# A change to a kernel

A Trainium2 kernel in raw Bass. Each change is traced through the code before it is run; then its result is given, and at the end why.

## The kernel

This version passes the check below. Parts that the changes do not touch are left out, as marked.

~~~python
from contextlib import ExitStack
import numpy as np
import concourse.bass as bass
from concourse import mybir
F32 = mybir.dt.float32
F32R = mybir.dt.float32r
BF16 = mybir.dt.bfloat16
I32 = mybir.dt.int32
ALU = mybir.AluOpType
ACT = mybir.ActivationFunctionType
AX = mybir.AxisListType
P = 128
D = 256
KT = D // P
S = 256
QT = S // P
S2 = 120
H = 16
HD = D // H
PAIRS = H // 2
VW = 32
E = 8
# ... lines 23 to 28 left out
class Signal:
    def __init__(self, sem, per, steps):
        self.sem, self.per, self.start, at = sem, per, [], 0
# ... lines 32 to 34 left out
    def at(self, L, n, k=None):
# ... lines 36 to 38 left out
class Chain:
    def __init__(self, eng, sem):
        self.eng, self.sem, self.base, self.k = eng, sem, 0, 0
# ... lines 42 to 47 left out
    def at(self, k=None):
        return self.base * LINKS + (self.k if k is None else k)
    def close(self):
        assert self.k < LINKS
        self.eng.sem_inc(self.sem, LINKS - self.k)
def flamingo_block(nc, io, out, B):
    ctx = ExitStack()
    with ctx:
        def sb(name, shape, dt=F32):
            return ctx.enter_context(nc.sbuf_tensor(name, shape, dt))
        def sem(name):
            return ctx.enter_context(nc.semaphore(name))
# ... lines 60 to 69 left out
        ident = sb("ident", [P, P])
        identb = sb("identb", [P, P], BF16)
        earlier = sb("earlier", [P, E, E])
        ones_col = sb("ones_col", [P, VW])
        zeros = sb("zeros", [P, S])
        neg_half = sb("neg_half", [P, QT])
        gates_in = sb("gates_in", [P, 4])
        tg = sb("tg", [P, 4])
        first_w = ["wq0", "wk0", "wv0", "wo0"]
        later_w = ["uo_f", "wq1", "wk1", "wv1", "wo1"]
        w = {n: sb("w_" + n, [P, KT, D]) for n in first_w + later_w}
        col0 = ["bq0", "bk0", "bf", "bi", "bc", "in_c"]
        col1 = ["bq1", "bk1", "bq2", "bk2"]
        col = {n: sb("col_" + n, [P, KT]) for n in col0 + col1}
        row0 = ["bv0", "bo0"]
        row1 = ["bo_f", "bv1", "bo1", "bv2"]
        row = {n: sb("row_" + n, [P, D]) for n in row0 + row1}
        b_gate = sb("b_gate", [P, E])
        b_exp = sb("b_exp", [3 * 32, D], F32R)
        split_w = ["wf", "uf", "wi", "ui", "wc", "uc", "wo_f"]
        NEXP = KT * E * D
        NSPLIT = max(len(split_w) * KT * D, NEXP + 3 * KT * D + KT * E)
        parts_w = sb("parts_w", [P, 2, NSPLIT], F32R)
# ... lines 93 to 99 left out
        w_exp = split_view(0, KT, E, D)
        for i, n in enumerate(("wq2", "wk2")):
            ws[n] = split_view(NEXP + i * KT * D, KT, D)
        ws["wv2_gate"] = split_view(NEXP + 2 * KT * D, KT, D + E)
# ... lines 104 to 117 left out
        xt1, cell_parts = turned_parts[:, 0], turned_parts[:, 1]
        qhl = sb("qhl", [P, 2, KT, S], F32R)
        khl = sb("khl", [P, 2, KT, S], F32R)
        q_stack = sb("q_stack", [P, 2, PAIRS, S], F32R)
        STACK = 3 * HD * 2
        SHIFTED = STACK + 4
        k_stack = sb("k_stack", [P, 2, 2, PAIRS * S], F32R)
        vx = sb("vx", [P, 2, 2, H, VW])
        mask_i = sb("mask_i", [P, QT, S2], I32)
        mask_ti = sb("mask_ti", [P, S], I32)
# ... lines 128 to 133 stand in the diff
        shift_t = sb("shift_t", [P, 2, S], F32R)
        NPR = 4
        probs = sb("probs", [P, NPR, 2 * S])
        att_t = sb("att_t", [P, 4, S])
        rec = sb("rec", [P, QT, H])
# ... lines 139 to 143 left out
        cell = sb("cell", [P, KT, S])
# ... lines 145 to 147 left out
        by_layer = sb("by_layer", [P, 5, KT * S])
        gf, gi, gc, ca, cb = (by_layer[:, i].rearrange("p (k t) -> p k t", k=KT) for i in range(5))
        probs_g = by_layer[:, 0:NPR]
        acc = [[by_layer[:, 2 * s + a].rearrange("p (t d) -> p t d", t=QT) for a in range(2)] for s in range(2)]
        ebias = by_layer[:, 4].rearrange("p (t d) -> p t d", t=QT)
        acc_tile = [[by_layer[:, 2 * s:2 * s + 2, t * D:(t + 1) * D] for t in range(QT)] for s in range(2)]
        scaled = [y2, att_n]
        lg = sb("lg", [P, QT, E])
        nmx = sb("nmx", [P, QT])
        ge = sb("ge", [P, QT, E])
        gsum = sb("gsum", [P, QT])
        grec = sb("grec", [P, QT])
        cmp1 = sb("cmp1", [P, QT, E, E])
        cmp2 = sb("cmp2", [P, QT, E, E])
        rank = sb("rank", [P, QT, E])
        comb = sb("comb", [P, 2, QT, E])
        comb_hl = sb("comb_hl", [P, QT, 3 * 32], F32R)
# ... lines 165 to 168 left out
        score = bank("score", 2)
        o_ps = bank("o_ps", 2)
        dense = bank("dense", 2)
        NU = [PAIRS, PAIRS, 2 * PAIRS]
# ... lines 173 to 181 stand in the diff
        halved = sem("halved")
        gates_ready = sem("gates_ready")
        layer_done = sem("layer_done")
        cell_final = sem("cell_final")
        cu_ready = sem("cu_ready")
        shift_rows_set = sem("shift_rows_set")
        dve_chain = sem("dve_chain")
        passed = sem("passed")
        x_loaded = signal("x_loaded", 16, 32, 16)
        ctx_loaded = signal("ctx_loaded", 16, 16, 0)
        mask_loaded = signal("mask_loaded", 32, 32, 0)
        prob_loaded = signal("prob_loaded", 0, 16, 0)
        res_loaded = signal("res_loaded", 16, 16, 16)
# ... lines 195 to 207 left out
        mask_k_ready = signal("mask_k_ready", 1, 1, 0)
# ... lines 209 to 255 left out
        bias_split = sem("bias_split")
# ... lines 257 to 262 left out
        KQ = [S2, S2, P]
        KN = [S2, S2, S]
        def tile_of(L, u):
            width = NH[L] // 2
# ... lines 267 to 344 stand in the diff
                sp.dma_start(queries[2 * BOTH:3 * BOTH], q_d[L][n, 0]).then_inc(stack_loaded.sem, 16)
                for par in range(2):
                    for i, part in enumerate((0, 0, 1)):
                        at = BOTH * i + HD * par
                        sp.dma_start(k_stack[at:at + HD, slot, par, 0:PAIRS * KN[L]].bitcast(F32),
                                     k_d[L][n, part, HD * par:HD * (par + 1)]).then_inc(stack_loaded.sem, 16)
            def store_y(L, l):
                sp.wait_ge(y_ready.sem, y_ready.at(L, l))
                sp.dma_start(tokens([x1_d, x3_d, out][L][l]), y[:]).then_inc(y_stored.sem, 16)
            def cross_body(L, slot, m, n, l, r, p):
                if n is not None:
                    for part, ready in ((0, qh_ready), (1, ql_ready)):
                        store_parts(L, n, part, qhl, ready, q_d[L], S)
                    for part, ready in ((0, kh_ready), (1, kl_ready)):
                        store_parts(L, n, part, khl, ready, k_d[L], S2)
# ... lines 360 to 363 left out
                if L == 1 and p is not None:
                    sp.wait_ge(x2_ready.sem, x2_ready.at(1, p))
                    sp.dma_start(tokens(x2_d[p]), x2[:]).then_inc(x2_stored.sem, 16)
                if L == 0 and r is not None:
                    sp.wait_ge(hx_ready.sem, hx_ready.at(0, r))
                    sp.dma_start(tokens(hx_d[r]), hx[:]).then_inc(hx_stored.sem, 16)
            def experts_body(L, slot, m, n, l, r, p):
                if n is not None:
                    for part, ready in ((0, qh_ready), (1, ql_ready)):
                        store_parts(L, n, part, qhl, ready, q_d[L], S)
                if n is not None:
                    for part, ready in ((0, kh_ready), (1, kl_ready)):
                        store_parts(L, n, part, khl, ready, k_d[L], KN[L])
                    load_stacks(L, 1 - slot, n)
                if l is not None:
                    store_y(L, l)
# ... lines 380 to 386 stand in the diff
                if L == 1:
                    sp.wait_ge(x2_stored.sem, x2_stored.at(1, B - 1))
                if L < 2:
# ... lines 390 to 399 stand in the diff
                    pool.sem_inc(passed, 1)
                    pool.dma_start(hx_in[:], tokens(hx_d[p])).then_inc(x_loaded.sem, 16)
                else:
                    pool.wait_ge(xn_ready.sem, xn_ready.at(L, p - 1))
                pool.sem_inc(passed, 1)
                pool.dma_start(x_in[:], tokens([io["x"], x1_d, x3_d][L][p])).then_inc(x_loaded.sem, 16)
            def load_ctx(L, n):
                pool.wait_ge(v_made.sem, v_made.at(L, n - 1))
                pool.sem_inc(passed, 1)
                pool.dma_start(ctx_t[:], io["ctx_t"][n].rearrange("(k p) t -> p k t", p=P)).then_inc(ctx_loaded.sem, 16)
            def load_mask(L, n):
                pool.wait_ge(mask_k_ready.sem, mask_k_ready.at(L, n - 1))
                pool.wait_ge(mask_q_ready.sem, mask_q_ready.at(L, n - 1))
                pool.sem_inc(passed, 1)
                pool.dma_start(mask_i[:], io[f"mask{L}"][n].rearrange("(t p) k -> p t k", p=P))\
                    .then_inc(mask_loaded.sem, 16)
                pool.dma_start(mask_ti[0:S2, :], io[f"mask{L}_t"][n]).then_inc(mask_loaded.sem, 16)
            def recur(r):
                done = recur_done
                pool.wait_ge(gate_ready.sem, gate_ready.at(0, r, 3))
                pool.sem_inc(passed, 1)
                pool.tensor_scalar(by_layer[:, 0:2], by_layer[:, 0:2], 0.5, 0.5, ALU.mult, ALU.add)\
                    .then_inc(done.sem, 1)
                pool.wait_ge(done.sem, done.at(0, r, 1))
                pool.tensor_tensor(ca[:], gf[:], cell[:], ALU.mult).then_inc(done.sem, 1)
                pool.tensor_tensor(cb[:], gi[:], gc[:], ALU.mult).then_inc(done.sem, 1)
                pool.wait_ge(done.sem, done.at(0, r, 3))
                pool.tensor_tensor(cell[:], ca[:], cb[:], ALU.add).then_inc(done.sem, 1)
                pool.wait_ge(done.sem, done.at(0, r, 4))
                pool.sem_inc(passed, 1)
                pool.tensor_copy(cell_parts[:, 0], cell[:]).then_inc(done.sem, 1)
# ... lines 431 to 436 left out
            def gated_previous(p):
                pool.wait_ge(tanh_h.sem, tanh_h.at(1, p))
                pool.sem_inc(passed, 1)
                pool.tensor_scalar(hx_in[:], hx_in[:], tg[:, 2:3], None, ALU.mult).then_inc(gated_h.sem, 1)
            def after_tanh(p):
                pool.wait_ge(x2_stored.sem, x2_stored.at(1, p - 1))
                pool.sem_inc(passed, 1)
                pool.wait_ge(xn_ready.sem, xn_ready.at(1, p - 1))
                pool.sem_inc(passed, 1)
# ... lines 446 to 463 left out
            def rows_mask(L, n):
                pool.wait_ge(mask_loaded.sem, mask_loaded.at(L, n))
                pool.sem_inc(passed, 1)
                pool.wait_ge(tops_made.sem, tops_made.at(L, n - 1))
                pool.sem_inc(passed, 1)
                pool.tensor_scalar(mask_q[:], mask_i[:], MASKED, -MASKED, ALU.mult, ALU.add)\
                    .then_inc(mask_q_ready.sem, 1)
            def keys_mask(L, slot, n):
                pool.wait_ge(mask_loaded.sem, mask_loaded.at(L, n))
                pool.sem_inc(passed, 1)
# ... lines 474 to 477 left out
                pool.sem_inc(passed, 1)
                pool.tensor_scalar(mask_k[0:S2, slot, :], mask_ti[0:S2, :], MASKED, -MASKED, ALU.mult, ALU.add)\
                    .then_inc(mask_k_ready.sem, 1)
            def load_group(slot, n):
                pool.wait_ge(probs_g_ready.sem, probs_g_ready.at(1, n - 2))
                pool.sem_inc(passed, 1)
                pool.dma_start(prob_k[0:S2, slot, :], io["prob_t"][n]).then_inc(prob_loaded.sem, 16)
            def load_residual(L, l):
                pool.wait_ge(y_ready.sem, y_ready.at(L, l - 1))
                pool.sem_inc(passed, 1)
                if L == 1:
                    pool.wait_ge(x2_stored.sem, x2_stored.at(1, l))
                    pool.sem_inc(passed, 1)
                pool.dma_start(x_res[:], tokens([io["x"], x2_d, x3_d][L][l])).then_inc(res_loaded.sem, 16)
            def cell_root(l):
                pool.wait_ge(var1_ready.sem, var1_ready.at(0, l))
                pool.tensor_tensor(rstd1[:], var_eps1[:], neg_half[:], ALU.pow).then_inc(rstd1_ready.sem, 1)
            def spread_root(L, p):
                pool.wait_ge(var_ready.sem, var_ready.at(L, p))
                pool.tensor_tensor(rstd[:], var_eps[:], neg_half[:], ALU.pow).then_inc(rstd_ready.sem, 1)
# ... lines 498 to 546 left out
                    last_experts(slot, m, 2)
                    last_experts(slot, m, 3)
            def body(L, slot, m, n, l, r, p, ahead):
                (first_layer, second_layer, third_layer)[L](slot, m, n, l, r, p, ahead)
# ... lines 551 to 580 stand in the diff
                for k in range(KT):
                    act.activation(part[:, 0, k, 0:N], work[:, bk, k * S:k * S + N], ACT.Identity,
                                   bias=col[f"{b}{L}"][:, k:k + 1]).then_inc(ready.sem, 1)
            def gate(r, g):
                dst, b, s, bk = ((gf, "bf", 0.5, 1), (gi, "bi", 0.5, 0), (gc, "bc", 1.0, 1))[g]
# ... lines 586 to 588 left out
                for k in range(KT):
                    ins = act.activation(dst[:, k, :], dense[:, bk, k * S:(k + 1) * S], ACT.Tanh,
                                         bias=col[b][:, k:k + 1], scale=s)
                ins.then_inc(gate_ready.sem, 1)
            def hidden(r):
                act.wait_ge(hx_made.sem, hx_made.at(0, r))
                act.wait_ge(hx_stored.sem, hx_stored.at(0, r - 1))
                act.activation(hx[:], dense[:, 0, :], ACT.Copy).then_inc(hx_ready.sem, 1)
            def exponential(L, m, u):
                at = probs[0:KQ[L], u % NPR, :]
# ... lines 599 to 608 left out
            def rows_turned(L, n):
                act.wait_ge(xt_made.sem, xt_made.at(L, n))
                act.activation(xt[:], work[:, 0, :], ACT.Copy).then_inc(xt_ready.sem, 1)
            def cell_rows_turned(r):
                act.wait_ge(xt1_made.sem, xt1_made.at(0, r))
                act.activation(xt1[:, 0], dense[:, 0, :], ACT.Copy).then_inc(xt1_ready.sem, 1)
            def previous_tanh(p):
                act.wait_ge(pre_h.sem, pre_h.at(1, p))
                act.activation(hx_in[:], hx_in[:], ACT.Tanh).then_inc(tanh_h.sem, 1)
            def attended_half(L, l, g):
                act.wait_ge(pv_made.sem, pv_made.at(L, l, NH[L] * (g + 1)))
                act.wait_ge(att_made.sem, att_made.at(L, l - 1))
                act.activation(att_t[:, 2 * g:2 * g + 2, :], o_ps[:, g, :], ACT.Copy).then_inc(att_t_ready.sem, 1)
            def shift_half_turned(L, m, g):
                act.wait_ge(shift_t_made.sem, shift_t_made.at(L, m, g + 1))
                act.wait_ge(shift_moved.sem, shift_moved.at(L, m - 1, 16 * (g + 1)))
                act.activation(shift_t[0:H, g, :], work[0:H, 1, 0:S], ACT.Copy).then_inc(shift_t_ready.sem, 1)
            def move_half(L, slot, m, g):
                half = PAIRS // 2
# ... lines 628 to 630 left out
            def turned_back(L, r):
                act.wait_ge(att_n_made.sem, att_n_made.at(L, r))
                act.activation(att_n[:], work[:, 1, :], ACT.Copy).then_inc(att_n_ready.sem, 1)
# ... lines 634 to 706 left out
            def combined_turned(n):
                act.wait_ge(comb_t_made.sem, comb_t_made.at(2, n))
                act.activation(comb_t[:], work[0:3 * 32, 1, 0:S], ACT.Copy).then_inc(comb_t_ready.sem, 1)
            def bias_turned(n):
                act.wait_ge(ebias_made.sem, ebias_made.at(2, n))
                act.wait_ge(exp_summed.sem, exp_summed.at(2, n - 1, 1))
                act.activation(ebias, work[:, 1, :], ACT.Copy).then_inc(ebias_ready.sem, 1)
            def expert_rows_turned(slot, n):
                act.wait_ge(xt_made.sem, xt_made.at(2, n))
                act.wait_ge(exp_made.sem, exp_made.at(2, n - 2))
                act.activation(turned_parts[:, 1 - slot, 0], work[:, 0, :], ACT.Copy).then_inc(xt_ready.sem, 1)
            def expert(slot, m, pair, t):
# ... lines 719 to 726 left out
                for a in range(2):
                    e = 2 * pair + a
                    dst = acc[slot][a][:, t, :] if pair == 0 else scaled[t if pair == 1 else pair % 2][:, a, :]
# ... lines 730 to 778 left out
                    bias_turned(n)
                if m is not None:
                    expert(slot, m, 3, 1)
                    move_half(2, slot, m, 1)
# ... lines 783 to 789 stand in the diff
        def _(dve):
# ... lines 791 to 831 stand in the diff
                    dve.wait_ge(dve_chain, chain.at(ks[t]))
                    dve.sem_inc(passed, 1)
                    last = link(dve.bn_aggr(mean_var[:, t, :], st[:, t, :]))
                dve.wait_ge(dve_chain, chain.at(last))
                return dve.tensor_scalar(var[:], mean_var[:, :, 1], EPS, None, ALU.add)
            def normal(dst, src, mean_var, scale):
                for t in range(QT):
                    ins = dve.tensor_scalar(dst[:, t, :], src[:, t, :], mean_var[:, t, 0:1], scale[:, t:t + 1],
                                            ALU.subtract, ALU.mult)
                return ins
            def low(L, n, made, high, ready, part, bk, b, N):
                dve.wait_ge(high.sem, high.at(L, n))
                for k in range(KT):
                    dve.scalar_tensor_tensor(part[:, 1, k, 0:N], work[:, bk, k * S:k * S + N],
                                             col[f"{b}{L}"][:, k:k + 1], part[:, 0, k, 0:N].bitcast(F32),
                                             ALU.add, ALU.subtract).then_inc(ready.sem, 1)
            def queries_low(L, n):
                low(L, n, q_made, qh_ready, ql_ready, qhl, 1, "bq", S)
            def keys_low(L, n):
                low(L, n, k_made, kh_ready, kl_ready, khl, 0, "bk", KN[L])
            def values(L, slot, n):
                dve.wait_ge(v_made.sem, v_made.at(L, n))
                dve.wait_ge(pv_made.sem, pv_made.at(L, n - 2))
                for t in range(1 if L < 2 else 2):
                    ins = dve.tensor_tensor(
                        vx[0:KQ[L], slot, t, :, 0:HD],
# ... lines 858 to 867 left out
            def shift_half(L, m, g):
                half = slice(PAIRS * g, PAIRS * (g + 1))
# ... lines 870 to 896 left out
            def group(slot, m, u):
# ... lines 898 to 904 left out
                dve.tensor_tensor(probs_g[0:S2, u % NPR, :].rearrange("p (a q) -> p a q", a=2),
                                  probs[0:S2, u % NPR, :].rearrange("p (a q) -> p a q", a=2),
                                  prob_k[0:S2, slot, :].unsqueeze(1).to_broadcast([S2, 2, S]),
                                  ALU.mult).then_inc(probs_g_ready.sem, 1)
# ... lines 909 to 945 left out
            def cell_rows_low(r):
                dve.wait_ge(xt1_ready.sem, xt1_ready.at(0, r))
                dve.tensor_tensor(xt1[:, 1], dense[:, 0, :].rearrange("p (k t) -> p k t", k=KT),
                                  xt1[:, 0].bitcast(F32), ALU.subtract).then_inc(xt1_low.sem, 1)
# ... lines 950 to 1048 left out
            def expert(slot, m, pair):
# ... lines 1050 to 1053 left out
                for a in range(2):
                    e = 2 * pair + a
                    dst = acc[slot][a][:, 0, :]
# ... lines 1057 to 1059 left out
            def layer_output(slot, l):
# ... lines 1061 to 1070 left out
                dve.scalar_tensor_tensor(y[:], a, tg[:, 3:4], x_res[:], ALU.mult, ALU.add).then_inc(y_ready.sem, 1)
            def rows_low(slot, n):
                dve.wait_ge(xt_ready.sem, xt_ready.at(2, n))
                dve.tensor_tensor(turned_parts[:, slot, 1], work[:, 0, :].rearrange("p (k t) -> p k t", k=KT),
                                  turned_parts[:, slot, 0].bitcast(F32), ALU.subtract).then_inc(xt_low.sem, 1)
            def logits(n):
# ... lines 1077 to 1080 left out
                dve.tensor_reduce(nmx[:], lg[:], AX.X, ALU.max, negate=True).then_inc(logits_ready.sem, 1)
            def combine(slot, n):
# ... lines 1083 to 1101 left out
                high = comb_hl[:, :, 0:2 * 32].rearrange("p t (a e) -> p t a e", a=2)[:, :, :, 0:E]
                link(dve.tensor_copy(high, comb[:, slot].unsqueeze(2).to_broadcast([P, QT, 2, E])))
                dve.wait_ge(dve_chain, chain.at())
                dve.tensor_tensor(comb_hl[:, :, 2 * 32:2 * 32 + E], comb[:, slot], comb_hl[:, :, 0:E].bitcast(F32),
                                  ALU.subtract).then_inc(comb_ready.sem, 1)
# ... lines 1107 to 1148 left out
                    expert(slot, m, 3)
                if l is not None:
                    layer_output(1 - slot, l)
            def body(L, slot, m, n, l, r, p, number):
                chain.step(number)
# ... lines 1154 to 1173 stand in the diff
                    dve.tensor_tensor(cu[:], work[:, 0, :].rearrange("p (t d) -> p t d", t=QT),
                                      row["bo_f"][:].unsqueeze(1).to_broadcast([P, QT, D]), ALU.add)\
                        .then_inc(cu_ready, 1)
                    dve.memset(vx[:, :, :, :, HD:HD + 1], 0.0).then_inc(cu_ready, 1)
                    dve.wait_ge(cu_ready, 2)
                if L == 1:
                    dve.memset(vx[:, :, :, :, HD:HD + 1], 1.0).then_inc(cu_ready, 1)
                    dve.wait_ge(cu_ready, 3)
                if L < 2:
# ... lines 1183 to 1190 stand in the diff
                mm(dst, lhs[0], rhs[0], start=start, stop=False)
                mm(dst, lhs[0], rhs[1], start=False, stop=False)
                return mm(dst, lhs[1], rhs[0], start=False, stop=stop)
            def turn(dst, src):
                for t in range(QT):
                    for k in range(KT):
                        ins = pe.transpose(dst[:, k * S + t * P:k * S + (t + 1) * P], src[:, t, k * P:(k + 1) * P],
                                           ident[:])
                return ins
            def features(dst, weight, rhs, N):
                for o in range(KT):
                    for k in range(KT):
                        ins = mm(dst[:, o * S:o * S + N], weight[:, k, o * P:(o + 1) * P], rhs[:, k, 0:N],
                                 start=k == 0, stop=k == KT - 1)
                return ins
            def features3(dst, o, weights, rhs):
                n = len(weights) * KT
                for i in range(n):
                    wt, x, k = weights[i // KT], rhs[i // KT], i % KT
                    ins = mm3(dst[:, o * S:(o + 1) * S], [wt[:, part, k, o * P:(o + 1) * P] for part in range(2)],
                              [x[:, part, k, :] for part in range(2)], start=i == 0, stop=i == n - 1)
                return ins
            def rows(dst, lhs, weight, tiles=QT, M=P):
# ... lines 1214 to 1268 left out
            def tops(L, slot, m, u, l=None):
# ... lines 1270 to 1273 left out
                half = NH[L]
                if u < 2 or u in (half, half + 1) and l is not None:
                    read = clipped if L == 0 else probs_ready
                    pe.wait_ge(read.sem, read.at(L, m - 1, u + half - 1))
# ... lines 1278 to 1326 left out
            def products(L, slot, m, u):
                kq = KQ[L]
                _, kt = unit(L, u)
# ... lines 1330 to 1350 left out
            def second(L, slot, m, u, before):
# ... lines 1352 to 1357 left out
                if i < 2 and before is not None:
                    pe.wait_ge(tops_read.sem, tops_read.at(L, before, u - 1 if g else NU[L] + u - 1))
# ... lines 1360 to 1365 left out
            def turn_attended_tile(L, l, m, t):
# ... lines 1367 to 1383 left out
                dst = work[:, 1, :] if L < 2 else dense[:, t, :]
# ... lines 1385 to 1678 left out
                if n is not None:
                    expert_bias(n)
                if m is not None:
                    products(2, slot, m, 4)
# ... lines 1683 to 1694 stand in the diff
                    pe.wait_ge(v_ready.sem, v_ready.at(0, B - 1))
                    rows(work[:, 0, :], cell, w["uo_f"]).then_inc(cell_final, 1)
                if L < 2:
                    layer_end(pe, L)
def _layout(i):
    c = np.ascontiguousarray
    a = {k: np.asarray(v) for k, v in i.items()}
    z = {"x": a["x"], "ctx_t": c(a["ctx_1024"].transpose(0, 2, 1)),
         "mask0": c(a["mask_Bx1xSxS2_ik1"][:, 0]), "mask0_t": c(a["mask_Bx1xSxS2_ik1"][:, 0].transpose(0, 2, 1)),
         "mask1": a["mask_BxSxS2_ik1"], "mask1_t": c(a["mask_BxSxS2_ik1"].transpose(0, 2, 1)),
         "prob_t": c(a["fside_BxSxS2_0"].transpose(0, 2, 1)), "g_xattn": a["g_xattn"], "g_ffn": a["g_ffn"]}
# ... lines 1706 to 1710 left out
    for s, n in enumerate("qkv"):
# ... lines 1712 to 1716 left out
    z["in_c"] = a["L0_ffn_in_c"]
    z["w_gate"], z["b_gate"] = a["L1_ffn_W_gate"], a["L1_ffn_b_gate"]
    z["w_exp"], z["b_exp"] = a["L1_ffn_W_experts"], a["L1_ffn_b_experts"]
# ... lines 1720 to 1722 left out
    for L in range(3):
# ... lines 1724 to 1728 left out
def kernel(**inputs):
# ... lines 1730 to 1734 left out
    io = {n: nc.dram_tensor("in_" + n, a.shape, mybir.dt.from_np(a.dtype), kind="ExternalInput").ap()
# ... lines 1736 to 1740 left out
~~~

## The check

Each version is built for the chip and then run in the instruction-level simulator with its race detector on. The run must end, and the outputs must be finite and agree with the reference within bounds. A version can fail by a data race, a semaphore race, a deadlock, NaN or inf, wrong values, a read of memory that it has not written, or a refusal by the build. The simulator fills memory that was never written with NaN and refuses most reads of bytes that still belong to an earlier tile.

## Change 1, to the kernel above

~~~diff
--- before.py
+++ after.py
@@ -128,6 +128,7 @@
         mask_q = sb("mask_q", [P, QT, S2], BF16)
         mask_k = sb("mask_k", [P, 2, S], BF16)
         prob_k = sb("prob_k", [P, 2, S])
+        expert_raw = sb("expert_raw", [P, 4 * D])
         top = sb("top", [P, QT, H])
         top2 = sb("top2", [P, QT, H])
         shift_hl = sb("shift_hl", [P, QT, 2 * H], F32R)
@@ -173,9 +174,13 @@
         NH = [n // 2 for n in NU]
         first_in = sem("first_in")
         later_in = sem("later_in")
-        stage_in = [sem("stage0_in"), sem("stage1_in")]
-        stage_used = sem("stage_used")
-        split_done = sem("split_done")
+        rest_in = sem("rest_in")
+        gates_in_raw = [sem("gates0_in"), sem("gates1_in")]
+        bias_in = sem("bias_in")
+        experts_in = sem("experts_in")
+        split_high = sem("split_high")
+        split_low = sem("split_low")
+        stack_zeroed = sem("stack_zeroed")
         const_ready = sem("const_ready")
         zeroed = sem("zeroed")
         ones_cleared = sem("ones_cleared")
@@ -267,78 +272,90 @@
             return u % NH[L] // width, width * (u // NH[L]) + u % width
         def tokens(ap):
             return ap.rearrange("(t p) d -> p t d", p=P)
-        FIRST = [4, 2, 2]
+        FIRST = [4, 8, 2]
         STEPS = B + 4
-        def steps(eng, L, body):
+        def steps(eng, L, body, before={}):
             def step(t, slot):
                 def within(b):
                     return b if not isinstance(b, int) or 0 <= b < B else None
                 body(slot, within(t), within(t + 1), within(t - 1), within(t - 2) if L == 0 else None, within(t + 2),
                      t + L * STEPS + 2)
             for t in range(-2, FIRST[L]):
+                if t in before:
+                    before[t]()
                 step(t, t % 2)
             with eng.Fori(FIRST[L], B - 3, 2) as t:
                 step(t, 0)
                 step(t + 1, 1)
             for t in range(B - 2, B + 2):
+                if t in before:
+                    before[t]()
                 step(t, t % 2)
         def layer_end(eng, L):
             eng.drain().then_inc(layer_done, 1)
             eng.wait_ge(layer_done, 5 * (L + 1))
         def weight(n):
             return io[n].rearrange("(k p) o -> p k o", p=P)
-        first = [(ident[:], io["ident"])]
-        first += [(w[n][:], weight(n)) for n in first_w]
-        first += [(col[n][:], io[n]) for n in col0] + [(row[n][:], io[n].partition_broadcast(P)) for n in row0]
-        first += [(gates_in[:, 0:2], io["g_xattn"].partition_broadcast(P)),
-                  (gates_in[:, 2:4], io["g_ffn"].partition_broadcast(P))]
+        needed = [(ident[:], io["ident"])]
+        needed += [(w[n][:], weight(n)) for n in first_w[:3]]
+        needed += [(col[n][:], io[n]) for n in col0[:2]] + [(row["bv0"][:], io["bv0"].partition_broadcast(P))]
+        rest = [(w["wo0"][:], weight("wo0"))] + [(col[n][:], io[n]) for n in col0[2:]]
+        rest += [(row["bo0"][:], io["bo0"].partition_broadcast(P))]
+        rest += [(gates_in[:, 0:2], io["g_xattn"].partition_broadcast(P)),
+                 (gates_in[:, 2:4], io["g_ffn"].partition_broadcast(P))]
         later = [(w[n][:], weight(n)) for n in later_w]
         later += [(col[n][:], io[n]) for n in col1] + [(row[n][:], io[n].partition_broadcast(P)) for n in row1]
         later += [(b_gate[:], io["b_gate"].partition_broadcast(P)),
                   (earlier[:].rearrange("p a b -> p (a b)"), io["earlier"].partition_broadcast(P))]
-        NREADY = 7
-        stage = [probs[:].rearrange("p a b -> p (a b)"), by_layer[:, 0:4].rearrange("p a b -> p (a b)")]
+        NREADY = 6
         NW = KT * D
-        BIAS = 3 * NW + KT * E
-        def flat(part, at, n):
-            return parts_w[:, part, at:at + n]
-        rounds = [[], [], []]
-        for lo in (0, 4):
-            some = split_w[lo:lo + 4]
-            rounds[0].append(([(i * NW, D, 0, weight(n)) for i, n in enumerate(some)],
-                              (flat(0, lo * NW, len(some) * NW), flat(1, lo * NW, len(some) * NW), len(some) * NW)))
-        for k in range(KT):
-            rounds[2].append(([(0, D, 0, io["w_exp"][:, k * P:(k + 1) * P, :].rearrange("e p o -> p e o"))],
-                              (flat(0, k * E * D, E * D), flat(1, k * E * D, E * D), E * D)))
-        rest = [(i * NW, D, 0, weight(n)) for i, n in enumerate(("wq2", "wk2"))]
-        rest += [(2 * NW, D + E, 0, weight("wv2")), (2 * NW, D + E, D, weight("w_gate"))]
-        rest += [(BIAS, D, 0, io["b_exp"].unsqueeze(1), 32 * i) for i in range(3)]
-        rounds[2].append((rest, (flat(0, NEXP, 3 * NW + KT * E), flat(1, NEXP, 3 * NW + KT * E), 3 * NW + KT * E)))
-        numbered = [(L, r) for L in (0, 2) for r in rounds[L]]
-        loaded = [sum(16 * len(r[0]) for _, r in numbered[i % 2:i + 1:2]) for i in range(len(numbered))]
-        def load_rounds(eng, L, only=None):
-            for i, (of, (loads, _)) in enumerate(numbered):
-                if of != L:
-                    continue
-                if i >= 2:
-                    eng.wait_ge(stage_used, i - 1)
-                for at, pitch, lo, src, *lane in loads:
-                    lanes, chunks, width = src.shape
-                    first_lane = lane[0] if lane else 0
-                    dst = stage[i % 2][first_lane:first_lane + lanes, at:at + chunks * pitch]
-                    dst = dst.rearrange("p (k o) -> p k o", k=chunks)
-                    eng.dma_start(dst[:, :, lo:lo + width], src).then_inc(stage_in[i % 2], 16)
+        gates_raw = [probs[:].rearrange("p a b -> p (a b)"), by_layer[:, 0:3].rearrange("p a b -> p (a b)")]
+        GATE_CHUNKS = [(0, 4 * NW), (4 * NW, 7 * NW)]
+        gate_weights = [(gates_raw[i // 4][:, i % 4 * NW:(i % 4 + 1) * NW].rearrange("p (k o) -> p k o", k=KT), weight(n))
+                        for i, n in enumerate(split_w)]
+        bias_raw = by_layer[:, 4, 0:D]
+        bias_loads = [(bias_raw[32 * i:32 * i + E], io["b_exp"]) for i in range(3)]
+        FEW = 4
+        EXPERT_CHUNKS = [(i * FEW * D, (i + 1) * FEW * D) for i in range(KT * E // FEW)]
+        EXPERT_CHUNKS += [(NEXP, NEXP + 2 * NW), (NEXP + 2 * NW, NSPLIT)]
+        def columns(at, n, pitch):
+            return expert_raw[:, at:at + n * pitch].rearrange("p (k o) -> p k o", k=n)
+        expert_weights = [[(columns(0, FEW, D), io["w_exp"][e:e + FEW, k * P:(k + 1) * P, :].rearrange("e p o -> p e o"))]
+                          for k in range(KT) for e in range(0, E, FEW)]
+        expert_weights += [[(columns(i * NW, KT, D), weight(n)) for i, n in enumerate(("wq2", "wk2"))]]
+        values_at = columns(0, KT, D + E)
+        expert_weights += [[(values_at[:, :, 0:D], weight("wv2")), (values_at[:, :, D:D + E], weight("w_gate"))]]
+        arrived = [sum(16 * len(c) for c in expert_weights[:i + 1]) for i in range(len(expert_weights))]
         block = ctx.enter_context(nc.Block())
         @block.sync
         def _(sp):
-            for dst, src in first:
+            for dst, src in needed:
                 sp.dma_start(dst, src).then_inc(first_in, 16)
+            for dst, src in rest:
+                sp.dma_start(dst, src).then_inc(rest_in, 16)
+            def load_later(part):
+                for dst, src in later[part]:
+                    sp.dma_start(dst, src).then_inc(later_in, 16)
+            def load_experts(i):
+                if i > 0:
+                    sp.wait_ge(split_low, len(GATE_CHUNKS) + i)
+                for dst, src in expert_weights[i]:
+                    sp.dma_start(dst, src).then_inc(experts_in, 16)
+                if i == 0:
+                    for dst, src in bias_loads:
+                        sp.dma_start(dst, src).then_inc(bias_in, 16)
+            half = len(later) // 2
+            sp_before = [{2: lambda: load_later(slice(0, half)), 3: lambda: load_later(slice(half, None))},
+                         {i + 1: lambda i=i: load_experts(i) for i in range(len(EXPERT_CHUNKS))}, {}]
             def store_parts(L, n, part, hl, ready, dst, N):
                 sp.wait_ge(ready.sem, ready.at(L, n))
                 sp.dma_start(dst[n, part].rearrange("(m r) (j t) -> (r j) m t", m=KT, t=N),
                              hl[:, part, :, 0:N].bitcast(F32)).then_inc(parts_stored.sem, 16)
             def load_stacks(L, slot, n):
                 sp.wait_ge(parts_stored.sem, parts_stored.at(L, n))
+                if L == 0 and isinstance(n, int) and n < 2:
+                    sp.wait_ge(shift_rows_set, 4 * (n + 1))
+                    sp.wait_ge(stack_zeroed, n + 1)
                 sp.wait_ge(scores_made.sem, scores_made.at(L, n - 2))
                 queries = q_stack[:, slot].rearrange("p j t -> p (j t)").bitcast(F32)
                 sp.dma_start(queries[0:2 * BOTH], q_d[L][n].rearrange("l r n -> (l r) n")).then_inc(stack_loaded.sem, 16)
@@ -380,7 +397,7 @@
             def body(L, slot, m, n, l, r, p):
                 (cross_body if L < 2 else experts_body)(L, slot, m, n, l, r, p)
             for L in range(3):
-                steps(sp, L, lambda slot, m, n, l, r, p, number: body(L, slot, m, n, l, r, p))
+                steps(sp, L, lambda slot, m, n, l, r, p, number: body(L, slot, m, n, l, r, p), sp_before[L])
                 sp.wait_ge(y_stored.sem, y_stored.at(L, B - 1))
                 if L == 0:
                     sp.wait_ge(hx_stored.sem, hx_stored.at(0, B - 1))
@@ -390,10 +407,6 @@
                     layer_end(sp, L)
         @block.gpsimd
         def _(pool):
-            pool.memset(neg_half[:], -0.5).then_inc(const_ready, 1)
-            pool.memset(ones_col[:], 0.0).then_inc(ones_cleared, 1)
-            pool.wait_ge(ones_cleared, 1)
-            pool.memset(ones_col[:, HD:HD + 1], 1.0).then_inc(const_ready, 1)
             def load_x(L, p):
                 if L == 1:
                     pool.wait_ge(x2_ready.sem, x2_ready.at(1, p - 1))
@@ -551,30 +564,58 @@
             def step(L, slot, m, n, l, r, p):
                 ahead = None if p is None or (isinstance(p, int) and p == B - 1) else p + 1
                 body(L, slot, m, n, l, r, p, ahead)
-            load_rounds(pool, 0)
+            def shift_rows(slot):
+                for par in range(2):
+                    pool.memset(k_stack[STACK:SHIFTED, slot, par].bitcast(F32), float(par)).then_inc(shift_rows_set, 1)
+                pool.wait_ge(shift_rows_set, 4 * slot + 2)
+                for par in range(2):
+                    pool.memset(k_stack[STACK:STACK + 2, slot, par].bitcast(F32), 1.0 - par).then_inc(shift_rows_set, 1)
+                pool.wait_ge(shift_rows_set, 4 * slot + 4)
+            def split_experts_low(i):
+                at, end = EXPERT_CHUNKS[i]
+                pool.wait_ge(split_high, len(GATE_CHUNKS) + i + 1)
+                pool.sem_inc(passed, 1)
+                pool.tensor_tensor(parts_w[:, 1, at:end], expert_raw[:, 0:end - at], parts_w[:, 0, at:end].bitcast(F32),
+                                   ALU.subtract).then_inc(split_low, 1)
+            pool_before = [{-1: lambda: shift_rows(0), 0: lambda: shift_rows(1)},
+                           {i + 2: lambda i=i: split_experts_low(i) for i in range(len(EXPERT_CHUNKS))}, {}]
             for L in range(3):
-                if L == 2:
-                    load_rounds(pool, 2)
                 load_x(L, 0)
+                if L == 0:
+                    pool.memset(neg_half[:], -0.5).then_inc(const_ready, 1)
+                    pool.memset(ones_col[:], 0.0).then_inc(ones_cleared, 1)
+                    pool.wait_ge(ones_cleared, 1)
+                    pool.memset(ones_col[:, HD:HD + 1], 1.0).then_inc(const_ready, 1)
                 for t in range(-2, FIRST[L]):
+                    if t in pool_before[L]:
+                        pool_before[L][t]()
                     step(L, t % 2, *[b if 0 <= b < B else None for b in (t, t + 1, t - 1, t - 2, t + 2)])
                 with pool.Fori(FIRST[L], B - 5, 2) as t:
                     step(L, 0, t, t + 1, t - 1, t - 2, t + 2)
                     step(L, 1, t + 1, t + 2, t, t - 1, t + 3)
                 for t in range(B - 4, B + 2):
+                    if t in pool_before[L]:
+                        pool_before[L][t]()
                     step(L, t % 2, *[b if 0 <= b < B else None for b in (t, t + 1, t - 1, t - 2, t + 2)])
                 if L < 2:
                     layer_end(pool, L)
         @block.scalar
         def _(act):
-            for dst, src in later:
-                act.dma_start(dst, src).then_inc(later_in, 16)
-            act.wait_ge(first_in, 16 * len(first))
-            act.activation(tg[:], gates_in[:], ACT.Tanh).then_inc(gates_ready, 1)
-            act.wait_ge(const_ready, NREADY)
-            for k in range(KT):
-                act.activation(cell[:, k, :], zeros[:], ACT.Identity, bias=col["in_c"][:, k:k + 1])\
-                    .then_inc(gates_ready, 1)
+            for i, (dst, src) in enumerate(gate_weights):
+                act.dma_start(dst, src).then_inc(gates_in_raw[i // 4], 16)
+            def first_cell():
+                act.wait_ge(rest_in, 16 * len(rest))
+                act.activation(tg[:], gates_in[:], ACT.Tanh).then_inc(gates_ready, 1)
+                act.wait_ge(const_ready, NREADY)
+                for k in range(KT):
+                    act.activation(cell[:, k, :], zeros[:], ACT.Identity, bias=col["in_c"][:, k:k + 1])\
+                        .then_inc(gates_ready, 1)
+            def split_experts_high(i):
+                at, end = EXPERT_CHUNKS[i]
+                act.wait_ge(experts_in, arrived[i])
+                act.activation(parts_w[:, 0, at:end], expert_raw[:, 0:end - at], ACT.Copy).then_inc(split_high, 1)
+            act_before = [{0: first_cell},
+                          {i + 2: lambda i=i: split_experts_high(i) for i in range(len(EXPERT_CHUNKS))}, {}]
             def high(L, n, made, ready, part, bk, b, N):
                 act.wait_ge(made.sem, made.at(L, n))
                 act.wait_ge(parts_stored.sem, parts_stored.at(L, n - 1))
@@ -783,7 +824,7 @@
             def body(L, slot, m, n, l, r, p):
                 (first_layer, second_layer, third_layer)[L](slot, m, n, l, r, p)
             for L in range(3):
-                steps(act, L, lambda slot, m, n, l, r, p, number: body(L, slot, m, n, l, r, p))
+                steps(act, L, lambda slot, m, n, l, r, p, number: body(L, slot, m, n, l, r, p), act_before[L])
                 if L < 2:
                     layer_end(act, L)
         @block.vector
@@ -791,41 +832,47 @@
             chain = Chain(dve, dve_chain)
             link = chain.link
             dve.memset(zeros[:], 0.0).then_inc(const_ready, 1)
-            dve.memset(q_stack[:].bitcast(F32), 0.0).then_inc(zeroed, 1)
-            dve.memset(k_stack[:].bitcast(F32), 0.0).then_inc(zeroed, 1)
             dve.memset(vx[:], 0.0).then_inc(zeroed, 1)
-            dve.wait_ge(zeroed, 3)
-            dve.memset(k_stack[STACK:STACK + 2, :, 0].bitcast(F32), 1.0).then_inc(shift_rows_set, 1)
-            dve.memset(k_stack[STACK:SHIFTED, :, 1].bitcast(F32), 1.0).then_inc(shift_rows_set, 1)
-            dve.wait_ge(shift_rows_set, 2)
-            dve.memset(k_stack[STACK:STACK + 2, :, 1].bitcast(F32), 0.0).then_inc(const_ready, 1)
-            dve.memset(vx[:, :, :, :, HD:HD + 1], 1.0).then_inc(const_ready, 1)
-            dve.wait_ge(first_in, 16 * len(first))
-            dve.tensor_copy(identb[:], ident[:]).then_inc(const_ready, 1)
-            for n in ("bf", "bi"):
-                dve.tensor_scalar(col[n][:], col[n][:], 0.5, None, ALU.mult).then_inc(halved, 1)
-            dve.wait_ge(halved, 2)
-            dve.tensor_copy(nmx[:], zeros[:, 0:QT]).then_inc(const_ready, 1)
-            def split_rounds(L):
-                for i, (of, (_, (high, low, n))) in enumerate(numbered):
-                    if of != L:
-                        continue
-                    dve.wait_ge(stage_in[i % 2], loaded[i])
-                    src = stage[i % 2][:, 0:n]
-                    ins = dve.tensor_copy(high, src)
-                    ins.then_inc(split_done, 1)
-                    dve.wait_ge(split_done, i + 1)
-                    if low is not None:
-                        ins = dve.tensor_tensor(low, src, high.bitcast(F32), ALU.subtract)
-                    else:
-                        ins = dve.tensor_copy(nmx[:], zeros[:, 0:QT])
-                    ins.then_inc(stage_used, 1)
-            split_rounds(0)
-            dve.wait_ge(gates_ready, 1 + KT)
-            dve.tensor_copy(cell_parts[:, 0], cell[:]).then_inc(halved, 1)
-            dve.wait_ge(halved, 3)
-            dve.tensor_tensor(cell_parts[:, 1], cell[:], cell_parts[:, 0].bitcast(F32), ALU.subtract)\
-                .then_inc(halved, 1)
+            def first_stack():
+                dve.memset(k_stack[0:STACK, 0].bitcast(F32), 0.0).then_inc(stack_zeroed, 1)
+            def other_stack():
+                dve.memset(k_stack[0:STACK, 1].bitcast(F32), 0.0).then_inc(stack_zeroed, 1)
+                dve.wait_ge(zeroed, 1)
+                dve.memset(vx[:, :, :, :, HD:HD + 1], 1.0).then_inc(const_ready, 1)
+                dve.tensor_copy(nmx[:], zeros[:, 0:QT]).then_inc(const_ready, 1)
+                dve.wait_ge(first_in, 16 * len(needed))
+                dve.tensor_copy(identb[:], ident[:]).then_inc(const_ready, 1)
+                split_gate_chunk(0)
+            def split_gate_chunk(i):
+                at, end = GATE_CHUNKS[i]
+                dve.wait_ge(gates_in_raw[i], 16 * (end - at) // NW)
+                dve.tensor_copy(parts_w[:, 0, at:end], gates_raw[i][:, 0:end - at]).then_inc(split_high, 1)
+                dve.wait_ge(split_high, i + 1)
+                dve.tensor_tensor(parts_w[:, 1, at:end], gates_raw[i][:, 0:end - at], parts_w[:, 0, at:end].bitcast(F32),
+                                  ALU.subtract).then_inc(split_low, 1)
+            def split_gates():
+                dve.wait_ge(rest_in, 16 * len(rest))
+                for n in ("bf", "bi"):
+                    dve.tensor_scalar(col[n][:], col[n][:], 0.5, None, ALU.mult).then_inc(halved, 1)
+                split_gate_chunk(1)
+                dve.wait_ge(gates_ready, 1 + KT)
+                dve.tensor_copy(cell_parts[:, 0], cell[:]).then_inc(halved, 1)
+                dve.wait_ge(halved, 3)
+                dve.tensor_tensor(cell_parts[:, 1], cell[:], cell_parts[:, 0].bitcast(F32), ALU.subtract)\
+                    .then_inc(halved, 1)
+            def split_bias():
+                dve.memset(b_exp[:].bitcast(F32), 0.0).then_inc(bias_split, 1)
+                dve.memset(comb_hl[:].bitcast(F32), 0.0).then_inc(bias_split, 1)
+                dve.wait_ge(bias_in, 16 * len(bias_loads))
+                dve.wait_ge(bias_split, 2)
+                for i in range(3):
+                    lanes = slice(32 * i, 32 * i + E)
+                    dve.tensor_copy(b_exp[lanes, :], bias_raw[lanes, :]).then_inc(bias_split, 1)
+                dve.wait_ge(bias_split, 5)
+                lanes = slice(32, 32 + E)
+                dve.tensor_tensor(b_exp[lanes, :], bias_raw[lanes, :], b_exp[lanes, :].bitcast(F32), ALU.subtract)\
+                    .then_inc(bias_split, 1)
+            dve_before = [{-1: first_stack, 0: other_stack, 1: split_gates}, {3: split_bias}, {}]
             def spread(st, mean_var, var, src):
                 ks = [link(dve.bn_stats(st[:, t, :], src[:, t, :])) for t in range(QT)]
                 for t in range(QT):
@@ -1154,20 +1201,7 @@
                 (first_layer, second_layer, third_layer)[L](slot, m, n, l, r, p)
                 chain.close()
             for L in range(3):
-                if L == 2:
-                    split_rounds(2)
-                    dve.memset(b_exp[:].bitcast(F32), 0.0).then_inc(bias_split, 1)
-                    dve.memset(comb_hl[:].bitcast(F32), 0.0).then_inc(bias_split, 1)
-                    dve.wait_ge(bias_split, 2)
-                    bias = stage[(len(numbered) - 1) % 2][:, BIAS:BIAS + D]
-                    for i in range(3):
-                        lanes = slice(32 * i, 32 * i + E)
-                        dve.tensor_copy(b_exp[lanes, :], bias[lanes, :]).then_inc(bias_split, 1)
-                    dve.wait_ge(bias_split, 5)
-                    lanes = slice(32, 32 + E)
-                    dve.tensor_tensor(b_exp[lanes, :], bias[lanes, :], b_exp[lanes, :].bitcast(F32), ALU.subtract)                        .then_inc(bias_split, 1)
-                    dve.wait_ge(bias_split, 6)
-                steps(dve, L, lambda slot, m, n, l, r, p, number: body(L, slot, m, n, l, r, p, number))
+                steps(dve, L, lambda slot, m, n, l, r, p, number: body(L, slot, m, n, l, r, p, number), dve_before[L])
                 if L == 0:
                     dve.wait_ge(later_in, 16 * len(later))
                     dve.wait_ge(cell_final, 1)
@@ -1183,8 +1217,11 @@
                     layer_end(dve, L)
         @block.tensor
         def _(pe):
-            pe.wait_ge(first_in, 16 * len(first))
-            pe.wait_ge(const_ready, NREADY)
+            pe.wait_ge(first_in, 16 * len(needed))
+            def gates_split():
+                pe.wait_ge(split_low, len(GATE_CHUNKS))
+                pe.wait_ge(halved, 4)
+            pe_before = [{0: lambda: pe.wait_ge(const_ready, NREADY), 2: gates_split}, {}, {}]
             def mm(dst, lhs, rhs, start=True, stop=True):
                 return pe.matmul(dst, lhs, rhs, start=start, stop=stop, skip_group_check=True)
             def mm3(dst, lhs, rhs, start, stop):
@@ -1683,12 +1720,10 @@
             def body(L, slot, m, n, l, r, p):
                 (first_layer, second_layer, third_layer)[L](slot, m, n, l, r, p)
             for L in range(3):
-                if L == 0:
-                    pe.wait_ge(stage_used, len(rounds[0]))
-                    pe.wait_ge(halved, 4)
                 if L == 2:
-                    pe.wait_ge(stage_used, len(numbered))
-                steps(pe, L, lambda slot, m, n, l, r, p, number: body(L, slot, m, n, l, r, p))
+                    pe.wait_ge(split_low, len(GATE_CHUNKS) + len(EXPERT_CHUNKS))
+                    pe.wait_ge(bias_split, 6)
+                steps(pe, L, lambda slot, m, n, l, r, p, number: body(L, slot, m, n, l, r, p), pe_before[L])
                 if L == 0:
                     pe.wait_ge(later_in, 16 * len(later))
                     pe.wait_ge(cell_ready.sem, cell_ready.at(0, B - 1))
~~~

### Trace

1. Hunks in order.
- Adds `expert_raw` [P, 1024] F32.
- Swaps the `stage_*` semaphores for `rest_in`, `gates_in_raw`, `bias_in`, `experts_in`, `split_high`, `split_low`, `stack_zeroed`.
- `FIRST[1]` 2 to 8; `steps` gains `before`; initial loads split into `needed` and `rest`; `NREADY` 7 to 6; chunk tables.
- SP: `rest`, later and expert loads; two new waits in `load_stacks`. Pool: constants moved, `shift_rows`, `split_experts_low`.
- ACT: gate weight loads, `first_cell`, `split_experts_high`. DVE: `first_stack`, `other_stack`, `split_gates`, `split_bias`; the `q_stack` memset goes.
- PE: waits on `needed`, then at t=0 and t=2, then before layer 2.

2. Growth is 1024 * 4 = 4096 bytes per partition. Several allocations are in left-out lines, so no total can be formed. The printed ones are large (`parts_w` 45184, `k_stack` 32768, `q_stack` 16384, nine weights 18432), so some risk stays.

3. Does `NREADY = 6` match? Increments: `zeros`, `neg_half`, `ones_col`, the `vx` ones, `nmx`, `identb`. That is six. The old seventh was the `k_stack` row memset. Both waiters ask for the full six, so the mix of DVE and Pool increments is harmless.

4. Shift rows. `STACK` = 96, `SHIFTED` = 100. Par 0 gets 0.0 on rows 96 to 99, then 1.0 on 96 and 97; par 1 gets 1.0, then 0.0 on 96 and 97. The old code left the same values. Slot 0 ends at count 4 and slot 1 at 8, with waits at 2, 4, 6, 8. SP waits `4 * (n + 1)` for n=0, 1: 4 and 8. At t=-1, n=0 goes to slot 0; at t=0, n=1 to slot 1. Pool and DVE prepare each slot before the same t, so SP cannot be starved.

5. Is an unzeroed row read? DVE clears `k_stack[0:STACK, slot]`, and the loads fill 16 of every 32 rows after `stack_zeroed`. `q_stack` rows 0 to 95 are loaded whole by `queries[0:2 * BOTH]` and `[2 * BOTH:3 * BOTH]`. Rows 96 to 99 belong to `move_half`, whose address lines are left out, as are the PE operand bounds. The name `SHIFTED` gives 100, and no printed read goes past it.

6. `vx`: at t=-1 `values(0, 1, 0)` or its slot twin writes columns 0 to 15 without `zeroed`. Is the memset unfinished? `spread` at t=-2 waits on `dve_chain` for instructions issued after that memset, and the Trainium skill's PSUM page calls the VectorE queue strict FIFO. The ones column is written after `zeroed` 1, is disjoint from `values`, and is covered by PE's `const_ready` wait before t=0.

7. `neg_half`: `spread_root` can now run at t=-2 before any `const_ready` wait. Both accesses are Pool's. Between them stands `pool.wait_ge(ones_cleared, 1)`, met by a later full-width Pool memset. Each core handles its own partitions in turn, so all cores have left `neg_half` behind. That closes it.

8. Late `rest`. PE never waits on `rest_in`; might it read `wo0` early? Output projection belongs to l=0, t=1. Its operand passes through ACT's `attended_half`, and ACT waited `rest_in` in `first_cell` before t=0. `bo0` and `tg` on DVE follow the t=1 waits on `rest_in` and `gates_ready` 3. `bq0`, `bk0`, `bv0` are in `needed`, which PE waits for before making what their readers consume.

9. Gate weights in `probs`: 4 * 512 = 2048 columns, exact. Can ACT's first exponential overwrite them while DVE splits? `const_ready` reaches 6 before `split_gate_chunk(0)`, so that wait does not help. The scores of m=0, however, need the shift rows, which DVE's `shift_half` makes in step 0 after the split in program order; the exponential follows PE's use of them. Chunk 1 fills `by_layer[:, 0:3]` (1536 columns). Its first layer 0 writer is `gate(0, g)` at t=2, fed by PE after `halved` 4 and `split_low` 2. `halved` counts bf, bi and two cell parts: four. DMA waits are 64 and 48 for four and three loads.

10. Initial cycles? ACT t=0 waits for DVE t=0; DVE t=1 waits for ACT t=0; PE t=2 waits for DVE t=1. No edge points back.

11. Expert chunks: four of 1024, then 4096..5120 and 5120..5648 (528 = 2 * 264). With k = i // 2 and e = 0 or 4, the layout equals `split_view(0, KT, E, D)`. `arrived` = 16, 32, 48, 64, 96, 128. For i=0, SP loads before t=1, ACT waits 16 before t=2, Pool waits `split_high` 3, then `split_low` becomes 3. SP before t=2 waits `2 + 1` = 3 and loads chunk 1. Middle i=3: SP waits 5. Last i=5: SP waits 7 before t=6, ACT and Pool work before t=7, `split_low` ends at 8, which PE asks.

12. Does this lockstep close a cycle? SP before t=2 needs Pool and ACT through step 1. Printed Pool waits such as `x2_stored.at(1, p - 1)` concern p-1 = t+1, stored by SP in step t-1; `load_residual` needs x2 of an older l. SP has already completed step 1. No printed wait needs SP's next step.

13. Overwrites: `expert_raw` is reloaded only after Pool's low part, which itself waited for ACT's high part. `parts_w` gate data was last read in layer 0, before `layer_end`. Pool and ACT both handle SBUF here, and subtract into F32R is legal in form as with existing users.

14. Bias: `by_layer[:, 4, 0:256]` is loaded before t=1 of layer 1. `probs_g` covers slots 0 to 3 only; `cb` ended in layer 0 and `ebias` starts in layer 2. `bias_split` runs 2, 5, 6, and PE waits 6. Only loaded lanes are read.

15. Peeling: layer 1 runs -2..7, then from 8 to B-3, tail from B-2; Pool's tail starts at B-4. Keys up to 7 would repeat only if B < 12. B is not printed; for 16 the loops run 8..13 and 8..11, exactly joined.

16. Later loads go out before t=2 and t=3, and PE and DVE wait for all of them after layer 0.

17. Forecast: no certain fault is found. The riskiest new access is the gate split from `probs` beside the first exponential, closed by DVE order through `shift_half`. Space and hidden operand bounds remain.

Verdict before the run: it passes the check (chance of passing: 80 in 100).

### Result

The version passed the check.

## Why change 1 passed

A near version failed with a data race:

~~~text
RaceCondition: Serialization hazard (Pool instruction with Q7 core 0 writing SBUF partitions 96-111 then Pool instruction with Q7 core 6 writing SBUF partitions 96-111): the earlier instruction is Pool instruction #18 and engine Pool is only synchronized with Pool instructions through #16 when the current instruction issues; two Q7 cores both reading, or both writing, the same 16 SBUF partitions at the same time can corrupt data and hang the Pool engine (seen on trn2 hardware). Make the Pool engine wait for the earlier instruction's completion before it issues the current one.
Earlier instruction:
[cut]
~~~

From that version to this one (the hunks that bear on the fault; 4 others are left out):

~~~diff
--- before.py
+++ after.py
@@ -566,8 +567,9 @@
             def shift_rows(slot):
                 for par in range(2):
-                    pool.memset(k_stack[STACK:SHIFTED, slot, par].bitcast(F32), float(par)).then_inc(stack_zeroed, 1)
-                pool.wait_ge(stack_zeroed, 2 * (slot + 1))
+                    pool.memset(k_stack[STACK:SHIFTED, slot, par].bitcast(F32), float(par)).then_inc(shift_rows_set, 1)
+                pool.wait_ge(shift_rows_set, 4 * slot + 2)
                 for par in range(2):
-                    pool.memset(k_stack[STACK:STACK + 2, slot, par].bitcast(F32), 1.0 - par).then_inc(stack_cleared[slot], 1)
+                    pool.memset(k_stack[STACK:STACK + 2, slot, par].bitcast(F32), 1.0 - par).then_inc(shift_rows_set, 1)
+                pool.wait_ge(shift_rows_set, 4 * slot + 4)
             def split_experts_low(i):
                 at, end = EXPERT_CHUNKS[i]
~~~

The tightest place is `shift_rows` in the Pool block. Its memsets start at partition `STACK` = 96, so Q7 core 0 serves partitions 96-111. An ordinary full-width Pool instruction has core 6 on those same partitions. Two cores writing the same 16 partitions without a completion wait between them is the hazard in the message.

In the passing version the last two memsets increment `shift_rows_set`, and `pool.wait_ge(shift_rows_set, 4 * slot + 4)` holds Pool until both have finished. Only then can a later Pool instruction starting at partition 0 be issued.

The near version ended `shift_rows` on two memsets that incremented `stack_cleared[slot]`, and no Pool wait followed them there. Its only wait, on `stack_zeroed`, covered the first pair. The message fits: instruction #18 has core 0 writing 96-111, while Pool is synchronized only through #16. Likely #18 is the last memset of a `shift_rows` call and the later one a Pool write starting at partition 0; the pair is cut from the message. The rule comes from the message; the GPSIMD page supports it by saying that consecutive Pool instructions are no barrier between cores.

The opposite turn, from full-width `ones_col` to the first `shift_rows(0)` memset, has left-out lines between; the passing run reports no hazard.

On a chip. No chip run of this version is shown, and a pass in the simulator leaves that open.

The trace in hindsight. The forecast was right, but no step decided this hazard. Step 4 counted the waits at 2, 4, 6, 8 correctly and used them for value order and SP start, not for the change of start partition.

Step 7, "Each core handles its own partitions in turn", holds for the full-width pair examined there, but not for memsets starting at 96, where core 0 serves 96-111.

Step 3: "Both waiters ask for the full six" stands: the printed waiters on `const_ready` are ACT and PE, two.

Step 8: "DVE follow the t=1 waits on `rest_in` and `gates_ready` 3" stands: 1 + KT = 3.

Steps 2, 5, 9 and 12 rested on left-out lines. The pass settles step 2's space doubt and, for the simulator only, step 5's operand bounds.

To carry over. When Pool instructions that start at a partition other than 0 are added, check that a Pool wait or an explicit drain covers the last of them before Pool's next instruction with another start partition in which a different Q7 core writes the same 16 partitions that they write, or reads the same ones that they read, and check the opposite turn in the same way, whatever semaphore other engines use.
